# A change to a kernel

A Trainium2 kernel in raw Bass. Each change is traced through the code before it is run; then its result is given, and at the end why.

## The inputs

From the reference program:

~~~python
kernel_name = 'mk_decoder_postln_d1_seqx_r4_c090d8'
~~~

The reference program's inputs, by name, type and shape:

~~~text
x: float32 [4, 512, 512]
ctx_2048: float32 [4, 64, 512]
L0_attn_Wq: float32 [512, 512]
L0_attn_Wk: float32 [512, 512]
L0_attn_Wv: float32 [512, 512]
L0_attn_Wo: float32 [512, 512]
L0_xattn_ln_w: float32 [512]
L0_xattn_ln_b: float32 [512]
L0_xattn_wq: float32 [2048, 512]
L0_xattn_wq_scale: float32 []
L0_xattn_q_in_scale: float32 [512]
L0_xattn_wqx: float32 [2048, 512]
L0_xattn_wqx_scale: float32 []
L0_xattn_qx_in_scale: float32 [512]
L0_xattn_wk: float32 [1024, 512]
L0_xattn_wk_scale: float32 []
L0_xattn_k_in_scale: float32 [512]
L0_xattn_wv: float32 [1024, 512]
L0_xattn_wv_scale: float32 []
L0_xattn_v_in_scale: float32 [512]
L0_xattn_w_kv_x: float32 [2048, 512]
L0_xattn_qln_w: float32 [128]
L0_xattn_qln_b: float32 [128]
L0_xattn_kln_w: float32 [128]
L0_xattn_kln_b: float32 [128]
L0_xattn_qxln_w: float32 [128]
L0_xattn_qxln_b: float32 [128]
L0_xattn_kxln_w: float32 [128]
L0_xattn_kxln_b: float32 [128]
L0_xattn_wproj: float32 [512, 4096]
L0_xattn_proj_w_scale: float32 []
L0_xattn_proj_in_scale: float32 []
L0_xattn_proj_smooth: float32 [4096]
L0_ffn_w_gate_up: float32 [4096, 512]
L0_ffn_w_down: float32 [512, 2048]
~~~

## The kernel

This version passes the check below. Parts that the changes do not touch are left out, as marked.

~~~python
from contextlib import ExitStack
import concourse.bass as bass
from concourse import mybir
F32 = mybir.dt.float32
F16 = mybir.dt.float16
BF16 = mybir.dt.bfloat16
U16 = mybir.dt.uint16
ALU = mybir.AluOpType
ACT = mybir.ActivationFunctionType
AX = mybir.AxisListType
RADD = bass.bass_isa.ReduceOp.add
RMAX = bass.bass_isa.ReduceOp.max
P = 128
NB = 4
S = 512
D = 512
KT = D // P
ST = S // P
NG = 8
SC = 64
F = 2048
FT = F // P
EPS = 1e-5
# ... lines 24 to 27 left out
Q, QX, K, V = range(4)
WPART = ((Q,), (QX,), (K, V))
WCOL = {Q: 0, QX: 256, K: 512, V: 640}
# ... lines 31 to 33 left out
KVPART = ((0,), (1, 2), (3,), ())
# ... lines 35 to 37 left out
    def do(self, ins):
        ins.then_inc(self.sem, 1)
        self.n += 1
    def sync(self):
        self.eng.wait_ge(self.sem, self.base + self.n)
def build(nc, a, out):
    ctx = ExitStack()
    with ctx:
        def sem(name):
            return ctx.enter_context(nc.semaphore(name))
        def sb(stack, name, shape, dt=F32):
            return stack.enter_context(nc.sbuf_tensor(name, shape, dt))
        bank = [ctx.enter_context(nc.psum_tensor(f"bank{i}", [P, 512], F32)) for i in range(8)]
        S0, S1, T0, T1, OB, P0, P1, MB = bank
        SB_, TB_ = [S0, S1], [T0, T1]
        MBh = MB[:, :].bitcast(BF16)
        x1 = sb(ctx, "x1", [P, NB * ST, D])
# ... lines 55 to 70 left out
        pscale = sb(ctx, "pscale", [P, 1])
        smT = sb(ctx, "smT", [P, NG, 4])
        rsT = sb(ctx, "rsT", [P, NG, 4])
        cst = sb(ctx, "cst", [P, 6, 8])
        CPOW = cst[:, 4, 0:7]
# ... lines 76 to 80 left out
        winv = sb(ctx, "winv", [P, 2])
        bnB = sb(ctx, "bnB", [P, 7, 6])
        mvB = sb(ctx, "mvB", [P, 7, 2])
# ... lines 84 to 89 stand in the diff
        rstd = sb(ctx, "rstd", [P, ST])
        yb0 = sb(ctx, "yb0", [P, D], BF16)
        yb = sb(ctx, "yb", [P, 2, D], BF16)
        ymag = sb(ctx, "ymag", [P, D], BF16)
        yck = sb(ctx, "yck", [P, 2, D], BF16)
        ysum = sb(ctx, "ysum", [P, D], BF16)
# ... lines 96 to 98 left out
        Wq, Wk, Wv, Wo = (sb(stA, f"W{c}", [P, KT, D]) for c in "qkvo")
        xT = sb(stA, "xT", [P, 2, KT, S])
        qm = sb(stA, "qm", [P, ST, D])
        kA = sb(stA, "kA", [P, ST, D])
        vT = sb(stA, "vT", [P, KT, S])
        pA = sb(stA, "pA", [P, KT, D])
        xn = sb(stA, "xn", [P, ST, D])
# ... lines 106 to 110 left out
        stB = ExitStack()
        wst = sb(stB, "wst", [P, 2, KT, 256])
        whq = sb(stB, "whq", [P, 2, KT, 512], F16)
        wlq = sb(stB, "wlq", [P, 2, KT, 512], F16)
        whk = sb(stB, "whk", [P, KT, 256], F16)
        wlk = sb(stB, "wlk", [P, KT, 256], F16)
        wpst = sb(stB, "wpst", [P, 4, D])
# ... lines 118 to 124 stand in the diff
        kxr = sb(stB, "kxr", [P, P])
        VB = sb(stB, "VB", [P, 4, 256])
        kxn = sb(stB, "kxn", [P, P])
        qT = sb(stB, "qT", [P, 4, S])
        kT = sb(stB, "kT", [P, S])
        kxT = sb(stB, "kxT", [P, P])
        pr = sb(stB, "pr", [P, 2, S])
        prT = sb(stB, "prT", [P, 2, ST, 2, P])
        px = sb(stB, "px", [P, ST, 2, SC])
        pxT = sb(stB, "pxT", [P, ST, P])
        nmx = sb(stB, "nmx", [P, ST, 2])
        su = sb(stB, "su", [P, ST, 4])
        ri = sb(stB, "ri", [P, 2])
        xmx = sb(stB, "xmx", [P, ST, 2])
        rix = sb(stB, "rix", [P, ST, 2])
        cq = sb(stB, "cq", [P, 2, D], BF16)
        wa = sb(stB, "wa", [P, (W1 + W2)])
        stB.close()
# ... lines 143 to 156 left out
        yo = sb(stC, "yo", [P, 2, D])
# ... lines 158 to 165 left out
        names = """small_loaded x_loaded w_loadedq w_loadedk w_loadedv w_loadedo ctx_loaded
            wkx_loaded wpst_loaded
            ident_set insc_ready hlq_ready insc_max smax_ready gain_ready
            dve_own pool_own
            qA_made kA_made sA_made vA_made mA_made yA_made xA_turned
            qA_out kA_out pA_exp vA_out mA_out xA_out
# ... lines 172 to 178 stand in the diff
            xi_added xi_made xit_made xit_out gu_made silu_done h_made hr_added hb_ready ht_made ht_out dn_made y_ready
            varX_ready varY_ready rstdX_ready rstdY_ready yo_ready""".split()
# ... lines 181 to 186 left out
        TT = NB * NG
# ... lines 188 to 191 left out
        def split_weights(g, c, k):
            if c in (K, V):
                lo = WCOL[c] - WCOL[K]
                return whk[:, k, lo:lo + P], wlk[:, k, lo:lo + P]
            lo = WCOL[c]
            return whq[:, g % 2, k, lo:lo + 256], wlq[:, g % 2, k, lo:lo + 256]
        def staged(part, c, k):
            lo = WCOL[c] - WCOL[WPART[part % 3][0]]
# ... lines 200 to 203 left out
        def _(sp):
            def load_xT(b, slot):
                sp.dma_start(xT[:, slot], a["xT"][b].rearrange("(k p) n -> p k n", p=P)).then_inc(xt_loaded[slot], 16)
# ... lines 207 to 213 left out
            for b in range(NB):
                sp.dma_start(x1[:, b * ST:(b + 1) * ST], a["x"][b].rearrange("(t p) n -> p t n", p=P)).then_inc(s["x_loaded"], 16)
# ... lines 216 to 221 left out
            def load_proj(part):
                if part >= 2:
                    sp.wait_ge(s["wl_ready"], 2 * (part - 1))
                lo = WCOL[WPART[part % 3][0]]
                sp.dma_start(wst[:, part % 2], ktile(a["wcat"][part // 3])[:, :, lo:lo + 256]).then_inc(wst_loaded[part % 2], 16)
            def load_context(g):
                if g:
                    sp.wait_ge(s["kvx_made"], 2 * g)
                sp.dma_start(wkx[:], a["wkvx"][g].rearrange("(k p) n -> p k n", p=P)).then_inc(s["wkx_loaded"], 16)
# ... lines 231 to 234 left out
            def copy_vx(u):
                even, odd = (2 * u) % 4, (2 * u + 1) % 4
                sp.wait_ge(s["kvx_out"], u + 1)
# ... lines 238 to 268 left out
            sp.wait_ge(s["proj_q_made"], 4 * TT)
            sp.wait_ge(s["proj_kv_made"], 3 * TT)
# ... lines 271 to 292 left out
        def _(pe):
            mm = nc.tensor.matmul
# ... lines 295 to 306 left out
            def stage_a(b, slot, first):
                pe.wait_ge(xt_loaded[slot], 16 * (b // 2) + 16)
                if first:
                    pe.wait_ge(s["w_loadedq"], 16)
                for i in range(ST):
                    if not first:
                        pe.wait_ge(s["yA_added"], ST * b + (i + 1 - ST))
                    product(bank[i][:], lambda k: xT[:, slot, k, i * P:(i + 1) * P], lambda k: Wq[:, k, :]).then_inc(s["qA_made"], 1)
# ... lines 315 to 318 left out
                for i in range(ST):
                    pe.wait_ge(s["qA_out"], ST * b + i + 1)
                    product(bank[i][:], lambda k: xT[:, slot, k, i * P:(i + 1) * P], lambda k: Wk[:, k, :]).then_inc(s["kA_made"], 1)
# ... lines 322 to 328 left out
                for f in range(KT):
                    product(bank[f][:], lambda k: Wv[:, k, f * P:(f + 1) * P], lambda k: xT[:, slot, k, :]).then_inc(s["vA_made"], 1)
# ... lines 331 to 343 left out
            def project(dst, c, n, j):
                b = n % NB
                for k in range(KT):
                    for m, w in enumerate(split_weights(n // NB, c, k)):
                        ins = mm(dst, XQ[:, c, k, b * S + j * P:b * S + (j + 1) * P], w,
# ... lines 349 to 354 stand in the diff
                    ins = project(P0[:, 256 * i:256 * i + 256], c, n, j)
                ins.then_inc(s["proj_q_made"], 1)
            def proj_kv(n, part):
                if 3 * n + part:
                    pe.wait_ge(s["kv_out"], 3 * n + part)
                if n % NB == 0 and part == 0:
                    pe.wait_ge(s["wl_ready"], 6 * (n // NB) + 6)
                if part == 0:
                    pe.wait_ge(s["kvx_out"], n // 2 + 1)
                    if n >= 2:
                        pe.wait_ge(s["kxt_out"], (n - 1) // 2 + 1)
                for i, j in enumerate(KVPART[part]):
                    for c, lo in ((K, 0), (V, P)):
                        ins = project(P1[:, 256 * i + lo:256 * i + lo + P], c, n, j)
                ins.then_inc(s["proj_kv_made"], 1)
            def kvx(u):
                for k in range(KT):
                    ins = mm(P1[:, 0:256], cT[:, k, (u % 2) * P:(u % 2 + 1) * P], wkx[:, k, :], start=(k == 0), stop=(k == KT - 1))
                ins.then_inc(s["kvx_made"], 1)
            def turn_q(n, j):
                pe.wait_ge(s["nq_ready"], 4 * n + j + 1)
                for h in range(4):
# ... lines 377 to 389 stand in the diff
                n, st = T // ST, T % ST
# ... lines 391 to 396 stand in the diff
                if st == 0:
                    pe.wait_ge(s["pxt_out"], n + 1)
                    pe.wait_ge(s["vx_copied"], 32 * (n // 2) + 32)
                for h in range(2):
                    ins = mm(OB[:, (2 + h) * P:(3 + h) * P], VB[:, n % 4, h * P:(h + 1) * P], pxT[:, st, :], start=True, stop=True)
# ... lines 402 to 409 stand in the diff
            pe.wait_ge(s["xq_ready"], KT * (NB - 1))
            pe.wait_ge(s["ctx_loaded"], 16)
# ... lines 412 to 419 stand in the diff
                if j:
                    if j > 1:
                        pe.wait_ge(s["qt_out"], j - 1)
                    turn_q(0, j - 1)
            pe.wait_ge(s["qt_out"], 3)
            turn_k(0)
            turn_kx(0)
            def pair(g, b, first, last):
                n = 4 * g + b
                nxt = not (last and b == 3)
                for st in range(ST):
                    T = 4 * n + st
                    if st == 0:
                        pe.wait_ge(s["kt_out"], n + 1)
                    for h in range(2):
                        if T:
                            pe.wait_ge(s["exp_done"], 2 * T + (h - 1))
                        if h == 0:
                            pe.wait_ge(s["qt_out"], 4 * n + st + 1)
                        mm(SB_[h][:], qT[:, h, st * P:(st + 1) * P], kT[:, :], start=True, stop=True).then_inc(s["scores_made"], 1)
                    if st == 1:
                        pe.wait_ge(s["px_scaled"], n + 1)
                        pe.wait_ge(s["pt_out"], 2 * T - 1)
# ... lines 443 to 468 stand in the diff
                            pe.wait_ge(s["pxt_out"], n + 1)
                        elif T:
                            pe.wait_ge(s["pt_out"], 2 * T + (h - 1))
# ... lines 472 to 474 left out
                        if h == 0 and st == 0:
                            pe.wait_ge(s["qt_out"], 4 * n + 3)
                            turn_q(n, 3)
                        if h == 0 and st in (1, 2) and nxt:
                            if st == 1:
                                pe.wait_ge(s["xs_sub"], n + 1)
                            else:
                                pe.wait_ge(s["qt_out"], 4 * n + 4 + 1)
# ... lines 483 to 507 stand in the diff
                            for h in range(2):
                                ins = mm(MB[:, (t * 2 + h) * SC:(t * 2 + h + 1) * SC], qT[:, 2 + h, t * P:(t + 1) * P],
                                         kxT[:, (b % 2) * SC:(b % 2 + 1) * SC], start=True, stop=True)
                        ins.then_inc(s["xs_made"], 1)
# ... lines 512 to 520 stand in the diff
            for g in range(1, NG - 1):
                for b in range(NB):
                    pair(g, b, False, False)
            for b in range(NB):
# ... lines 525 to 531 stand in the diff
            def turn_x(t, par):
                pe.wait_ge(s["xi_made"], t + 1)
                if par or not (isinstance(t, int) and t == 0):
# ... lines 535 to 538 left out
            def gate_up(t, par, first):
                pe.wait_ge(s["xit_out"], t + 1)
                for j in range(4):
                    for half in range(2):
# ... lines 543 to 548 left out
                        col = half * F + j * D
# ... lines 550 to 571 left out
            pe.wait_ge(s["acc_done"], LT)
# ... lines 573 to 588 left out
        def _(act):
            act_f = nc.scalar.activation
            def copy(dst, src):
                return act_f(dst, src, ACT.Copy)
            def x_out(b):
                for k in range(KT):
# ... lines 595 to 597 left out
                    act_f(xL[:, k, :], bank[4 + k][:], ACT.Identity, bias=lnc[:, 1, k:k + 1], scale=lnc[:, 0, k:k + 1]).then_inc(s["xA_out"], 1)
            act.wait_ge(s["small_loaded"], 16 * 5)
            for b in range(NB):
                for i in range(ST):
                    act.wait_ge(s["qA_made"], ST * b + i + 1)
                    copy(qm[:, i, :], bank[i][:]).then_inc(s["qA_out"], 1)
                if b:
                    x_out(b - 1)
                for i in range(ST):
                    act.wait_ge(s["kA_made"], ST * b + i + 1)
                    copy(kA[:, i, :], bank[i][:]).then_inc(s["kA_out"], 1)
                for e in range(KT):
                    act.wait_ge(s["maxA_ready"], KT * b + e + 1)
                    act_f(pA[:, e, :], bank[4 + e][:], ACT.Exp, bias=mxA[:, e:e + 1], scale=0.25, accum_out=suA[:, e:e + 1]).then_inc(s["pA_exp"], 1)
                for f in range(KT):
                    act.wait_ge(s["vA_made"], KT * b + f + 1)
                    copy(vT[:, f, :], bank[f][:]).then_inc(s["vA_out"], 1)
                for f in range(KT):
                    act.wait_ge(s["mA_made"], KT * b + f + 1)
                    copy(qm[:, f, :], bank[4 + f][:]).then_inc(s["mA_out"], 1)
            x_out(NB - 1)
            def split_high(part, ks):
                act.wait_ge(wst_loaded[part % 2], 16 * (part // 2) + 16)
                for c in WPART[part % 3]:
                    for k in ks:
                        ins = act_f(split_weights(part // 3, c, k)[0], staged(part, c, k), ACT.Copy, scale=srel[:, c, k:k + 1])
                ins.then_inc(s["wh_ready"], 1)
            def rows_proj(g):
                act.wait_ge(s["wpst_loaded"], 16 * g + 16)
# ... lines 627 to 643 stand in the diff
                for half in range(2):
                    lo = half * SC
                    ins = copy(VB[lo:lo + SC, (2 * u + half) % 4, half * P:(half + 1) * P], P1[lo:lo + SC, P:2 * P])
                ins.then_inc(s["kvx_out"], 1)
            def qt_out(n, j):
                act.wait_ge(s["qt_made"], 4 * n + j + 1)
                for c in range(2):
                    ins = act_f(qT[:, 2 * c:2 * c + 2, j * P:(j + 1) * P], MB[:, c * 256:(c + 1) * 256].rearrange("p (h s) -> p h s", h=2),
                                ACT.Identity, scale=hlq[:, 2 * c:2 * c + 1], bias=hlq[:, 2 * c + 1:2 * c + 2])
                ins.then_inc(s["qt_out"], 1)
            def kt_out(n):
                act.wait_ge(s["kt_made"], n + 1)
                act_f(kT[:, :], MB[:, :], ACT.Identity, scale=hln[:, 2:3], bias=hln[:, 3:4]).then_inc(s["kt_out"], 1)
            def kxt_out(u):
                act.wait_ge(s["kxt_made"], u + 1)
                act_f(kxT[:, :], P1[:, 256:256 + P], ACT.Identity, scale=hln[:, 6:7], bias=hln[:, 7:8]).then_inc(s["kxt_out"], 1)
# ... lines 660 to 662 left out
            for part in range(3):
                split_high(part, (0, 1))
                split_high(part, (2, 3))
# ... lines 666 to 672 stand in the diff
            kxt_out(0)
            act.wait_ge(s["gain_ready"], 1)
            rows_proj(0)
            def sum_abs(g, b, n, first):
# ... lines 677 to 679 left out
                act_f(wa[:, 0:W1], wa[:, 0:W1], ACT.Abs, accum_out=asum[:, b, 0:1])
                act_f(wa[:, W1:W1 + W2], wa[:, W1:W1 + W2], ACT.Abs, accum_out=asum[:, b, 1:2]).then_inc(s["abs_made"], 1)
            def ob_out(T):
# ... lines 683 to 685 left out
                for c in range(4):
                    ins = act_f(yb[:, T % 2, c * P:(c + 1) * P], OB[:, c * P:(c + 1) * P], ACT.Copy, scale=rsT[:, T // 16, c:c + 1])
                ins.then_inc(s["ob_out"], 1)
            def pair(g, b, first, last):
                n = 4 * g + b
                nxt = not (last and b == 3)
                for st in range(ST):
                    T = 4 * n + st
                    for h in range(2):
                        act.wait_ge(s["max_ready"], 2 * T + h + 1)
                        if T:
                            act.wait_ge(s["pt_made"], 2 * T + (h - 1))
                        act_f(pr[:, h, :], SB_[h][:], ACT.Exp, bias=nmx[:, st, h:h + 1], accum_out=su[:, st, h:h + 1]).then_inc(s["exp_done"], 1)
# ... lines 699 to 712 stand in the diff
                            act.wait_ge(s["av_made"], T - 1)
                        copy(prT[:, st % 2, :, h, :], TB_[h][:].rearrange("p (t s) -> p t s", t=ST)).then_inc(s["pt_out"], 1)
                        if h == 0 and st == 0:
                            qt_out(n, 3)
                        if h == 0 and st in (1, 2) and nxt:
                            qt_out(n + 1, st - 1)
                        if h == 1 and st == 3 and nxt:
                            qt_out(n + 1, 2)
                    if st == 2:
                        if nxt and b % 2:
                            kxt_out((n + 1) // 2)
# ... lines 724 to 729 left out
                    if st == 0:
                        if nxt and b % 2:
                            kvx_out((n + 1) // 2)
# ... lines 733 to 739 stand in the diff
                for b in range(NB):
                    pair(g, b, False, False)
            for b in range(NB):
                pair(NG - 1, b, False, True)
            LT = 4 * TT
            ob_out(LT - 1)
            NT = NB * ST
            def xt_out(t, par):
                act.wait_ge(s["xit_made"], t + 1)
                copy(xiT[:, par, :, :], MBh[:, 0:512].rearrange("p (c s) -> p c s", c=4)).then_inc(s["xit_out"], 1)
            def xi_out(t, par):
                act.wait_ge(s["xi_added"], t + 1)
                if par or not (isinstance(t, int) and t == 0):
                    act.wait_ge(s["xit_made"], t)
                act_f(xib[:], xi[:], ACT.Copy, bias=-INT_ROUND).then_inc(s["xi_made"], 1)
            def silu(t, par, j, first=False):
# ... lines 756 to 758 left out
                act_f(hs[:, j % 2, :], bank[(2 * j) % 4][:], ACT.Silu, scale=am2[:, par, 0:1]).then_inc(s["silu_done"], 1)
            def hb_out(t, j, first):
# ... lines 761 to 763 left out
                act_f(hb[:, j * D:(j + 1) * D], hi_[:, j * D:(j + 1) * D], ACT.Copy, bias=-INT_ROUND).then_inc(s["hb_ready"], 1)
            def h_out(t, first):
                for u in range(2):
# ... lines 767 to 769 left out
                    copy(hT[:, 8 * u:8 * u + 8, :], bank[4 + u][:, :].bitcast(BF16).rearrange("p (c s) -> p c s", c=8)).then_inc(s["ht_out"], 1)
            for c in range(12):
                act.wait_ge(s["tern_scaled"], c + 1)
                act_f(tern(c), wch[:, c % NCH, :], ACT.Copy, bias=-INT_ROUND).then_inc(s["tern_int"], 1)
# ... lines 774 to 799 left out
        def _(dve):
# ... lines 801 to 840 left out
            v.tensor_scalar(geps[:], gain[:], EPS, None, ALU.mult).then_inc(s["hlq_ready"], 1)
            v.tensor_scalar(rsT[:, :, 0:2], rsT[:, :, 0:2], vgain[:, 0:1], None, ALU.mult).then_inc(s["gain_ready"], 1)
# ... lines 843 to 864 left out
            for b in range(NB):
# ... lines 866 to 868 left out
                for e in range(KT):
# ... lines 870 to 872 left out
                    v.tensor_scalar(mxA[:, e:e + 1], riA[:, e:e + 1], -0.25, None, ALU.mult).then_inc(s["maxA_ready"], 1)
                for e in range(KT):
# ... lines 875 to 877 left out
                    v.tensor_scalar(pA[:, e, :], pA[:, e, :], riA[:, e:e + 1], None, ALU.mult).then_inc(s["pA_scaled"], 1)
# ... lines 879 to 881 left out
                for i in range(ST):
                    dve.wait_ge(s["yA_made"], ST * b + i + 1)
                    v.tensor_tensor(x1[:, b * ST + i, :], bank[i][:], x1[:, b * ST + i, :], ALU.add).then_inc(s["yA_added"], 1)
                dve.wait_ge(s["yA_added"], ST * b + ST)
                ln_rows(lambda t: x1[:, b * ST + t, :], lambda t: x1[:, b * ST + t, :], None, False, 2 * b + 1)
                own.sync()
                ln_rows(lambda t: x1[:, b * ST + t, :], lambda t: xn[:, t, :], s["xn_ready"], True, 2 * b + 2)
            def split_low(part, half):
                dve.wait_ge(s["wh_ready"], 2 * part + half + 1)
                for c in WPART[part % 3]:
                    for k in (2 * half, 2 * half + 1):
                        wh, wl = split_weights(part // 3, c, k)
                        ins = v.scalar_tensor_tensor(out=wl, in0=staged(part, c, k), scalar=srel[:, c, k:k + 1],
# ... lines 895 to 903 stand in the diff
                        dve.wait_ge(s["kv_out"], 3 * n + j + 1)
                    v.bn_stats(bnB[:, 4 + i, :], KV[:, par, t, 0:P])
                    slots.append(4 + i)
                if j == 0 and n % 2 == 0:
                    dve.wait_ge(s["kvx_out"], n // 2 + 1)
                    v.bn_stats(bnB[:, 6, :], kxr[:, :])
                    slots.append(6)
                own.do(v.memset(pad[:], 0.0))
                own.sync()
# ... lines 913 to 928 stand in the diff
                    own.do(v.reciprocal(ri[:, h:h + 1], su[:, st, h:h + 1]))
                    own.sync()
                    v.tensor_scalar(pr[:, h, :], pr[:, h, :], ri[:, h:h + 1], None, ALU.mult).then_inc(s["pr_scaled"], 1)
            def round_terms(T):
                par = T % 2
                dve.wait_ge(s["ob_out"], T + 1)
                own.do(v.tensor_scalar(yb[:, par], yb[:, par], FP8_MAX, -FP8_MAX, ALU.min, ALU.max))
                own.sync()
                own.do(v.tensor_scalar(ymag[:].bitcast(U16), yb[:, par].bitcast(U16), 0x7F80, None, ALU.bitwise_and))
                own.sync()
                own.do(v.tensor_scalar(yck[:, par], ymag[:], FP8_TINY, FP8_ROUND, ALU.max, ALU.mult))
                own.sync()
                own.do(v.tensor_tensor(ysum[:], yb[:, par], yck[:, par], ALU.add))
                own.sync()
                if T >= 2:
                    dve.wait_ge(s["out_made"], T - 1)
                v.tensor_tensor(cq[:, par, :], ysum[:], yck[:, par], ALU.subtract).then_inc(s["cq_ready"], 1)
            def accumulate(T, slot):
                dve.wait_ge(s["out_made"], T + 1)
                v.scalar_tensor_tensor(out=x1[:, slot, :], in0=P0[:, :], scalar=pscale[:, 0:1], in1=x1[:, slot, :],
                                       op0=ALU.mult, op1=ALU.add).then_inc(s["acc_done"], 1)
            dve.wait_ge(s["yA_made"], ST * NB)
            dve.wait_ge(s["wh_ready"], 1)
            own.do(v.memset(mvB[:], 0.0))
            own.sync()
            for part in range(3):
                split_low(part, 0)
                split_low(part, 1)
            for j in range(4):
# ... lines 958 to 990 stand in the diff
                        xs = MB[:, :].rearrange("p (t h s) -> p t h s", h=2, t=ST)
                        own.do(v.tensor_reduce(xmx[:, :, :], xs, AX.X, ALU.max))
                        own.sync()
                        v.tensor_tensor(px[:].rearrange("p t h s -> p (t h) s"), MB[:, :].rearrange("p (u s) -> p u s", s=SC),
                                        xmx[:].rearrange("p t h -> p (t h)").unsqueeze(2).to_broadcast([P, 2 * ST, SC]),
                                        ALU.subtract).then_inc(s["xs_sub"], 1)
                        dve.wait_ge(s["xexp_done"], n + 1)
                        own.do(v.tensor_reduce(su[:, :, 2:4], px[:, :, :, :], AX.X, ALU.add))
                        own.sync()
                        own.do(v.reciprocal(rix[:], su[:, :, 2:4]))
                        own.sync()
                        v.tensor_tensor(px[:].rearrange("p t h s -> p (t h) s"), px[:].rearrange("p t h s -> p (t h) s"),
                                        rix[:].rearrange("p t h -> p (t h)").unsqueeze(2).to_broadcast([P, 2 * ST, SC]),
                                        ALU.mult).then_inc(s["px_scaled"], 1)
                        if nxt:
                            head_stats(n + 1, 0, (b + 1) % 2)
            for b in range(NB):
                pair(0, b, True, False)
            for g in range(1, NG - 1):
                for b in range(NB):
                    pair(g, b, False, False)
            for b in range(NB):
                pair(NG - 1, b, False, True)
            LT = 4 * TT
            dve.wait_ge(s["abs_added"], NG)
            v.tensor_reduce(asum2[:], asum1[:].rearrange("p b w -> p w b"), AX.X, ALU.add).then_inc(s["abs_ready"], 1)
            accumulate(LT - 3, 13)
            round_terms(LT - 1)
            accumulate(LT - 2, 14)
            dve.wait_ge(s["absum_ready"], 1)
            own.do(v.tensor_scalar(wsc[:, 0:1], asum3[:, 0:1], 1.0 / (2 * F * D), EPS, ALU.mult, ALU.max))
            own.do(v.tensor_scalar(wsc[:, 1:2], asum3[:, 1:2], 1.0 / (F * D), EPS, ALU.mult, ALU.max))
            own.sync()
            own.do(v.reciprocal(winv[:], wsc[:]))
            own.sync()
            accumulate(LT - 1, 15)
            dve.wait_ge(s["acc_done"], LT)
            NT = NB * ST
            def stats(src, slot, done):
                own.do(v.bn_stats(bnC[:, slot, :], src))
                own.sync()
                v.memset(padC[:], 0.0)
                v.bn_aggr(mvC[:, slot, :], bnC[:, slot, :]).then_inc(done, 1)
            def scales(par, w, wait=None):
                own.do(v.tensor_scalar(am[:, w, 1:2], am[:, w, 0:1], EPS, 1.0 / 127.0, ALU.max, ALU.mult))
                own.sync()
                own.do(v.reciprocal(am2[:, par, 2 + w:3 + w], am[:, w, 1:2]))
                own.do(v.tensor_scalar(am2[:, par, w:w + 1], am[:, w, 1:2], wsc[:, w:w + 1], None, ALU.mult))
                own.sync()
            def x_stats(t):
                stats(x1[:, t, :], 0, s["varX_ready"])
            def x_prepare(t, par):
# ... lines 1043 to 1051 left out
                v.tensor_scalar(xi[:], x1[:, t, :], am2[:, par, 2:3], INT_ROUND, ALU.mult, ALU.add).then_inc(s["xi_added"], 1)
            def h_make(t, par, j):
                dve.wait_ge(s["gu_made"], 8 * t + 2 * j + 2)
                dve.wait_ge(s["silu_done"], 4 * t + j + 1)
                v.scalar_tensor_tensor(out=hh[:, par, j * D:(j + 1) * D], in0=bank[(2 * j + 1) % 4][:], scalar=am2[:, par, 0:1],
                                       in1=hs[:, j % 2, :], op0=ALU.mult, op1=ALU.mult).then_inc(s["h_made"], 1)
# ... lines 1058 to 1062 left out
            def h_round(t, par, j, first):
                if not first:
                    dve.wait_ge(s["hb_ready"], 4 * t + (j - 3))
                v.tensor_scalar(hi_[:, j * D:(j + 1) * D], hh[:, par, j * D:(j + 1) * D], am2[:, par, 3:4], INT_ROUND,
                                ALU.mult, ALU.add).then_inc(s["hr_added"], 1)
            def y_make(t, par):
                dve.wait_ge(s["dn_made"], t + 1)
                v.scalar_tensor_tensor(out=y[:], in0=bank[6][:], scalar=am2[:, par, 1:2], in1=x1[:, t, :],
                                       op0=ALU.mult, op1=ALU.add).then_inc(s["y_ready"], 1)
                dve.wait_ge(s["y_ready"], t + 1)
                stats(y[:], 1, s["varY_ready"])
            def y_out(t, par, stores):
# ... lines 1075 to 1077 left out
                v.tensor_scalar(yo[:, par], y[:], mvC[:, 1, 0:1], rsC[:, 1:2], ALU.subtract, ALU.mult).then_inc(s["yo_ready"], 1)
            def tern_scale(c):
                w = 0 if c < 8 else 1
                dve.wait_ge(chunk_loaded[c % NCH], 16 * (c // NCH + 1))
                v.tensor_scalar(wch[:, c % NCH, :], wch[:, c % NCH, :], winv[:, w:w + 1], INT_ROUND, ALU.mult, ALU.add).then_inc(s["tern_scaled"], 1)
# ... lines 1083 to 1100 left out
            def two_tiles(turn, first, last):
                for par in range(2):
# ... lines 1103 to 1116 left out
                    if not f:
                        stores = turn + (par - 1)
                        y_out(t - 1, 1 - par, None if isinstance(turn, int) and stores == 0 else stores)
                    if not last and not (isinstance(t, int) and t + 3 >= NT):
# ... lines 1121 to 1131 left out
        def _(pool):
# ... lines 1133 to 1135 left out
                own.do(g.memset(m[:], 0.0))
            own.sync()
            for m in (identf, identb):
                g.affine_select(out=m[:], in_=m[:], compare_op=ALU.not_equal, fill=1.0, base=0, pattern=[[-1, P]],
                                channel_multiplier=1).then_inc(s["ident_set"], 1)
            for i, c in enumerate((32.0, 1.0 / P, EPS, 0.5, -0.5)):
                own.do(g.memset(cst[:, i, :], c))
            own.do(g.memset(asum1[:], 0.0))
            own.sync()
            pool.wait_ge(s["insc_max"], 1)
            g.partition_all_reduce(smax[:], smaxp[:], P, RMAX).then_inc(s["smax_ready"], 1)
            for i in range(2 * NB):
                pool.wait_ge(s["varA_ready"], i + 1)
                own.do(g.tensor_tensor(vE[:], mv[:, :, 1], cst[:, 2, 0:ST], ALU.add))
                own.sync()
                g.tensor_tensor(rstd[:], vE[:], cst[:, 4, 0:ST], ALU.pow).then_inc(s["rstdA_ready"], 1)
            def deviations(tile):
# ... lines 1153 to 1159 stand in the diff
                for st in range(ST):
                    T = 4 * n + st
                    if nxt:
# ... lines 1163 to 1179 left out
            def deviation(slot, var, count, done):
# ... lines 1181 to 1183 left out
                g.tensor_tensor(rsC[:, slot:slot + 1], vC[:, slot:slot + 1], cst[:, 4, 0:1], ALU.pow).then_inc(done, 1)
# ... lines 1185 to 1236 left out
~~~

## The check

Each version is built for the chip and then run in the instruction-level simulator with its race detector on. The run must end, and the outputs must be finite and agree with the reference within bounds. A version can fail by a data race, a semaphore race, a deadlock, NaN or inf, wrong values, a read of memory that it has not written, or a refusal by the build. The simulator fills memory that was never written with NaN and refuses most reads of bytes that still belong to an earlier tile.

## Change 1, to the kernel above

~~~diff
--- before.py
+++ after.py
@@ -84,6 +84,7 @@
         pad = sb(ctx, "pad", [P, 1])
         gvar = sb(ctx, "gvar", [P, 7])
         rdev = sb(ctx, "rdev", [P, 7])
+        nbias = sb(ctx, "nbias", [P, 4])
         mv = sb(ctx, "mv", [P, ST, 2])
         bnA = sb(ctx, "bnA", [P, ST, 6])
         vE = sb(ctx, "vE", [P, ST])
@@ -118,7 +119,6 @@
         wp = sb(stB, "wp", [P, 4, D], BF16)
         wkx = sb(stB, "wkx", [P, KT, 256])
         cT = sb(stB, "cT", [P, KT, NB * SC])
-        raw = sb(stB, "raw", [P, D])
         nq = sb(stB, "nq", [P, 2, D])
         KV = sb(stB, "KV", [P, 2, ST, 256])
         kn = sb(stB, "kn", [P, ST, P])
@@ -172,7 +172,7 @@
             maxA_ready pA_scaled yA_added varA_ready rstdA_ready xn_ready xq_ready
             scores_made proj_q_made proj_kv_made kvx_made av_made pt_made qt_made kt_made kxt_made
             xs_made pxt_made out_made
-            max_ready exp_done raw_out kv_out kvx_out qt_out kt_out kxt_out ob_out pt_out pxt_out xexp_done
+            max_ready exp_done kn_ready kv_out kvx_out qt_out kt_out kxt_out ob_out pt_out pxt_out xexp_done
             bn_ready stats_ready nq_ready pr_scaled xs_sub px_scaled cq_ready acc_done
             wh_ready wl_ready wp_ready vx_cleared vx_copied
             abs_loaded abs_made abs_added abs_ready absum_ready tern_scaled tern_int tern_made
@@ -349,6 +349,8 @@
                                  start=(k == 0 and m == 0), stop=(k == KT - 1 and m == 1))
                 return ins
             def proj_q(n, j):
+                if 4 * n + j:
+                    pe.wait_ge(s["nq_ready"], 4 * n + j)
                 for i, c in enumerate((Q, QX)):
                     if n % NB == 0 and j == 0:
                         pe.wait_ge(s["wl_ready"], 6 * (n // NB) + 2 * (i + 1))
@@ -377,13 +379,13 @@
                     ins = nc.tensor.transpose(MB[:, h * P:(h + 1) * P], nq[:, j % 2, h * P:(h + 1) * P], identf[:])
                 ins.then_inc(s["qt_made"], 1)
             def turn_k(n):
-                pe.wait_ge(s["nq_ready"], 4 * n + 3)
+                pe.wait_ge(s["kn_ready"], 3 * n + 3)
                 for t in range(ST):
                     ins = nc.tensor.transpose(MB[:, t * P:(t + 1) * P], kn[:, t, :], identf[:])
                 ins.then_inc(s["kt_made"], 1)
             def turn_kx(n):
                 pe.wait_ge(s["ident_set"], 2)
-                pe.wait_ge(s["nq_ready"], 4 * n + 1)
+                pe.wait_ge(s["kn_ready"], 3 * n + 1)
                 pe.wait_ge(s["kv_out"], 3 * n + 3)
                 nc.tensor.transpose(P1[:, 256:256 + P], kxn[:, :], identf[:]).then_inc(s["kxt_made"], 1)
             def av(T):
@@ -391,6 +393,8 @@
                 pe.wait_ge(s["pt_out"], 2 * T + 2)
                 if T:
                     pe.wait_ge(s["ob_out"], T)
+                if T >= 2:
+                    pe.wait_ge(s["acc_done"], T - 1)
                 for t in range(ST):
                     mm(OB[:, 0:2 * P], KV[:, n % 2, t, P:2 * P], prT[:, st % 2, t, :, :].rearrange("p h s -> p (h s)"),
                        start=(t == 0), stop=(t == ST - 1))
@@ -402,8 +406,9 @@
                 ins.then_inc(s["av_made"], 1)
             def project_out(T):
                 pe.wait_ge(s["cq_ready"], T + 1)
+                pe.wait_ge(s["ob_out"], min(T + 2, 4 * TT))
                 for c in range(4):
-                    ins = mm(P0[:, :], cq[:, T % 2, c * P:(c + 1) * P], wp[:, c, :], start=(c == 0), stop=(c == 3))
+                    ins = mm(OB[:, :], cq[:, T % 2, c * P:(c + 1) * P], wp[:, c, :], start=(c == 0), stop=(c == 3))
                 ins.then_inc(s["out_made"], 1)
             pe.wait_ge(s["xA_out"], KT * NB)
             pe.wait_ge(s["yA_added"], ST * NB)
@@ -412,8 +417,6 @@
             pe.wait_ge(s["wkx_loaded"], 16)
             kvx(0)
             for j in range(4):
-                if j:
-                    pe.wait_ge(s["raw_out"], j)
                 if j < 3:
                     proj_kv(0, j)
                 proj_q(0, j)
@@ -443,26 +446,22 @@
                         for t in range(ST):
                             ins = nc.tensor.transpose(T0[:, t * P:(t + 1) * P], px[:, t, :, :].rearrange("p h c -> p (h c)"), identf[:])
                         ins.then_inc(s["pxt_made"], 1)
-                    def next_proj():
-                        if T >= 3:
-                            pe.wait_ge(s["acc_done"], T - 2)
-                        if st < 3:
-                            proj_kv(n + 1, st)
-                        pe.wait_ge(s["raw_out"], 4 * n + 4 + st)
-                        proj_q(n + 1, st)
-                    if nxt and st in (1, 3):
-                        next_proj()
+                    if nxt and st in (1, 2):
+                        proj_kv(n + 1, st)
                     if T:
                         av(T - 1)
-                    if nxt and st == 2:
-                        next_proj()
+                    if nxt and st:
+                        proj_q(n + 1, st)
+                    if nxt and st == 0 and b % 2 == 0:
+                        proj_kv(n + 1, 0)
+                    if nxt and st == 0 and b % 2:
+                        pe.wait_ge(s["kv_out"], 3 * n + 3)
+                        if b == 3:
+                            pe.wait_ge(s["wkx_loaded"], 16 * g + 32)
+                        kvx((n + 1) // 2)
                     if nxt and st == 3:
                         pe.wait_ge(s["qt_out"], 4 * n + 4 + 2)
                         turn_k(n + 1)
-                    if st == 0 and T >= 2:
-                        pe.wait_ge(s["acc_done"], T - 2)
-                        pe.wait_ge(s["raw_out"], 4 * n + 4)
-                        project_out(T - 2)
                     for h in range(2):
                         pe.wait_ge(s["pr_scaled"], 2 * T + h + 1)
                         if st == 1 and h == 0:
@@ -483,25 +482,14 @@
                             turn_q(n + 1, st - 1)
                     if st == 2 and nxt and b % 2:
                         turn_kx(n + 1)
-                    if st and T >= 2:
+                    if T >= 2:
                         if b == 0 and st == 2:
                             pe.wait_ge(s["wp_ready"], g + 1)
-                        if T >= 3:
-                            pe.wait_ge(s["acc_done"], T - 2)
-                        pe.wait_ge(s["raw_out"], 4 * n + 4 + (st + 1 if nxt else 0))
                         project_out(T - 2)
                     if st == 3 and nxt:
                         pe.wait_ge(s["kt_out"], n + 2)
                         turn_q(n + 1, 2)
                     if st == 0:
-                        if nxt:
-                            if b % 2:
-                                pe.wait_ge(s["kv_out"], 3 * n + 3)
-                                if b == 3:
-                                    pe.wait_ge(s["wkx_loaded"], 16 * g + 32)
-                                kvx((n + 1) // 2)
-                            else:
-                                proj_kv(n + 1, 0)
                         pe.wait_ge(s["qt_out"], 4 * n + 4)
                         pe.wait_ge(s["kxt_out"], n // 2 + 1)
                         for t in range(ST):
@@ -512,9 +500,6 @@
                         if nxt:
                             if b % 2:
                                 proj_kv(n + 1, 0)
-                            if T >= 2:
-                                pe.wait_ge(s["acc_done"], T - 1)
-                            pe.wait_ge(s["raw_out"], 4 * n + 4)
                             proj_q(n + 1, 0)
             for b in range(NB):
                 pair(0, b, True, False)
@@ -525,7 +510,6 @@
                 pair(NG - 1, b, False, True)
             LT = 4 * TT
             av(LT - 1)
-            pe.wait_ge(s["acc_done"], LT - 2)
             project_out(LT - 2)
             pe.wait_ge(s["acc_done"], LT - 1)
             project_out(LT - 1)
@@ -627,17 +611,16 @@
                 for c in range(4):
                     ins = copy(wp[:, c, :], wpst[:, c, :])
                 ins.then_inc(s["wp_ready"], 1)
-            def raw_kv(n, j, par):
-                act.wait_ge(s["proj_q_made"], 4 * n + j + 1)
-                if not (isinstance(n, int) and 4 * n + j == 0):
-                    act.wait_ge(s["nq_ready"], 4 * n + j)
-                copy(raw[:, :], P0[:, :]).then_inc(s["raw_out"], 1)
-                kv_copy(n, j, par)
-            def kv_copy(n, part, par):
-                if KVPART[part]:
-                    act.wait_ge(s["proj_kv_made"], 3 * n + part + 1)
-                    lo, hi = KVPART[part][0], KVPART[part][-1] + 1
-                    copy(KV[:, par, lo:hi, :].rearrange("p t c -> p (t c)"), P1[:, 0:256 * (hi - lo)]).then_inc(s["kv_out"], 1)
+            def q_norm(n, j):
+                act.wait_ge(s["stats_ready"], 4 * n + j + 1)
+                for h in range(4):
+                    ins = act_f(nq[:, j % 2, h * P:(h + 1) * P], P0[:, h * P:(h + 1) * P], ACT.Identity,
+                                scale=rdev[:, h:h + 1], bias=nbias[:, h:h + 1])
+                ins.then_inc(s["nq_ready"], 1)
+            def kv_copy(n, part):
+                act.wait_ge(s["proj_kv_made"], 3 * n + part + 1)
+                lo, hi = KVPART[part][0], KVPART[part][-1] + 1
+                copy(KV[:, n % 2, lo:hi, :].rearrange("p t c -> p (t c)"), P1[:, 0:256 * (hi - lo)]).then_inc(s["kv_out"], 1)
             def kvx_out(u):
                 act.wait_ge(s["kvx_made"], u + 1)
                 copy(kxr[:, :], P1[:, 0:P])
@@ -666,7 +649,9 @@
             act.wait_ge(s["vx_cleared"], 1)
             kvx_out(0)
             for j in range(4):
-                raw_kv(0, j, 0)
+                if j < 3:
+                    kv_copy(0, j)
+                    q_norm(0, j)
                 if j:
                     qt_out(0, j - 1)
             kt_out(0)
@@ -699,14 +684,16 @@
                     if st == 1:
                         act.wait_ge(s["pxt_made"], n + 1)
                         copy(pxT[:, :, :].rearrange("p t s -> p (t s)"), T0[:, :]).then_inc(s["pxt_out"], 1)
-                    if nxt and st in (1, 3):
-                        raw_kv(n + 1, st, (b + 1) % 2)
+                    if st == 0:
+                        q_norm(n, 3)
+                    elif nxt:
+                        q_norm(n + 1, st - 1)
+                    if nxt and st in (1, 2):
+                        kv_copy(n + 1, st)
                     if T:
                         ob_out(T - 1)
                     if nxt and st == 3:
                         kt_out(n + 1)
-                    if nxt and st == 2:
-                        raw_kv(n + 1, st, (b + 1) % 2)
                     for h in range(2):
                         act.wait_ge(s["pt_made"], 2 * T + h + 1)
                         if h == 0 and T >= 2:
@@ -733,7 +720,7 @@
                         act.wait_ge(s["xs_sub"], n + 1)
                         act_f(px[:, :, :, :], px[:, :, :, :], ACT.Exp).then_inc(s["xexp_done"], 1)
                         if nxt:
-                            raw_kv(n + 1, 0, (b + 1) % 2)
+                            kv_copy(n + 1, 0)
             for b in range(NB):
                 pair(0, b, True, False)
             for g in range(1, NG - 1):
@@ -895,9 +882,9 @@
                                                      in1=wh, op0=ALU.mult, op1=ALU.subtract)
                 ins.then_inc(s["wl_ready"], 1)
             def head_stats(n, j, par):
-                dve.wait_ge(s["raw_out"], 4 * n + j + 1)
+                dve.wait_ge(s["proj_q_made"], 4 * n + j + 1)
                 for h in range(4):
-                    v.bn_stats(bnB[:, h, :], raw[:, h * P:(h + 1) * P])
+                    v.bn_stats(bnB[:, h, :], P0[:, h * P:(h + 1) * P])
                 slots = list(range(4))
                 for i, t in enumerate(KVPART[j]):
                     if i == 0:
@@ -913,16 +900,13 @@
                 for h in slots:
                     ins = v.bn_aggr(mvB[:, h, :], bnB[:, h, :])
                 ins.then_inc(s["bn_ready"], 1)
-            def head_norm(n, j, par):
+            def k_norm(n, j, par):
                 dve.wait_ge(s["stats_ready"], 4 * n + j + 1)
                 if j == 0 and n % 2 == 0:
                     v.tensor_scalar(kxn[:, :], kxr[:, :], mvB[:, 6, 0:1], rdev[:, 6:7], ALU.subtract, ALU.mult)
                 for i, t in enumerate(KVPART[j]):
-                    v.tensor_scalar(kn[:, t, :], KV[:, par, t, 0:P], mvB[:, 4 + i, 0:1], rdev[:, 4 + i:5 + i], ALU.subtract, ALU.mult)
-                for h in range(4):
-                    ins = v.tensor_scalar(nq[:, j % 2, h * P:(h + 1) * P], raw[:, h * P:(h + 1) * P], mvB[:, h, 0:1], rdev[:, h:h + 1],
-                                          ALU.subtract, ALU.mult)
-                ins.then_inc(s["nq_ready"], 1)
+                    ins = v.tensor_scalar(kn[:, t, :], KV[:, par, t, 0:P], mvB[:, 4 + i, 0:1], rdev[:, 4 + i:5 + i], ALU.subtract, ALU.mult)
+                ins.then_inc(s["kn_ready"], 1)
             def scale_rows(T, st):
                 for h in range(2):
                     dve.wait_ge(s["exp_done"], 2 * T + h + 1)
@@ -958,33 +942,27 @@
                 quant_x(NB - 1, j)
                 head_stats(0, j, 0)
                 if j < 3:
-                    head_norm(0, j, 0)
+                    k_norm(0, j, 0)
             def pair(g, b, first, last):
                 n = 4 * g + b
                 nxt = not (last and b == 3)
                 for st in range(ST):
                     T = 4 * n + st
-                    if T >= 3 and st != 1:
+                    if T >= 3:
                         accumulate(T - 3, (4 * b + st - 3) % 16)
                     for h in range(2):
                         dve.wait_ge(s["scores_made"], 2 * T + h + 1)
                         v.tensor_reduce(nmx[:, st, h:h + 1], SB_[h][:], AX.X, ALU.max, negate=True).then_inc(s["max_ready"], 1)
-                    if st == 0:
-                        head_norm(n, 3, b % 2)
-                    elif nxt:
-                        head_norm(n + 1, st - 1, (b + 1) % 2)
+                    if nxt and st:
+                        k_norm(n + 1, st - 1, (b + 1) % 2)
                     scale_rows(T, st)
-                    if nxt and st in (1, 3):
-                        head_stats(n + 1, st, (b + 1) % 2)
                     if T:
                         round_terms(T - 1)
-                    if nxt and st == 2:
+                    if nxt and st:
                         head_stats(n + 1, st, (b + 1) % 2)
                     if b < 3 and not last and st == 3:
                         split_low(3 * (g + 1) + b, 0)
                     if st == 0:
-                        if T >= 2:
-                            accumulate(T - 2, (4 * b - 2) % 16)
                         if b and not last:
                             split_low(3 * (g + 1) + b - 1, 1)
                         dve.wait_ge(s["xs_made"], n + 1)
@@ -1153,7 +1131,12 @@
                 pool.wait_ge(s["bn_ready"], tile + 1)
                 own.do(g.tensor_tensor(gvar[:], mvB[:, :, 1], geps[:], ALU.add))
                 own.sync()
-                g.tensor_tensor(rdev[:], gvar[:], CPOW, ALU.pow).then_inc(s["stats_ready"], 1)
+                if tile:
+                    pool.wait_ge(s["nq_ready"], tile)
+                own.do(g.tensor_tensor(rdev[:], gvar[:], CPOW, ALU.pow))
+                own.sync()
+                g.scalar_tensor_tensor(out=nbias[:], in0=mvB[:, 0:4, 0], scalar=-1.0, in1=rdev[:, 0:4],
+                                       op0=ALU.mult, op1=ALU.mult).then_inc(s["stats_ready"], 1)
             def pair(gr, b, first, last):
                 n = 4 * gr + b
                 nxt = not (last and b == 3)
~~~

### Trace

1. Diff, in order.
 - SBUF: `nbias` [P,4] is added, `raw` [P,512] removed.
 - Semaphore `raw_out` goes, `kn_ready` comes.
 - `proj_q`: new wait `nq_ready >= 4n+j` before writing P0.
 - `turn_k`, `turn_kx`: waits move to `kn_ready`.
 - `av`: new wait `acc_done >= T-1`.
 - `project_out`: waits `ob_out`, and writes OB instead of P0.
 - PE prologue and pair: `raw_out` and `acc_done` waits removed; projections reordered.
 - ACT: `raw_kv` becomes `q_norm` (P0 to nq) and `kv_copy`.
 - DVE: `head_stats` reads P0; `head_norm` becomes `k_norm`; `accumulate` calls are now uniform at T-3.
 - Pool: waits `nq_ready`, then computes `nbias` from mvB and rdev.

2. New operands. ACT `q_norm` reads PSUM P0 with [P,1] fp32 SBUF scale and bias, which ScalarE allows. DVE `bn_stats` has one PSUM input. Pool `scalar_tensor_tensor` uses only mvB, rdev and nbias, all SBUF. The Trainium skill names no rule against that op on GpSimd; some build risk stays. `nbias` is written before `stats_ready`, and every `q_norm` waits on `stats_ready >= 4n+j+1`, so it is never read unwritten. The value is P0·rdev − mean·rdev, the same normalisation.

3. Prologue. PE: kv0, q0, kv1 (`kv_out>=1`), q1 (`nq_ready>=1`), turn_q(0,0), kv2, q2, turn_q(0,1) after `qt_out>=1`, q3 (`nq_ready>=3`), turn_q(0,2). ACT: kv_copy0, q_norm0, kv_copy1, q_norm1, qt_out0, kv_copy2, q_norm2, qt_out1, qt_out2. DVE gives `kn_ready` 1, 2, 3. `turn_k(0)` needs 3 and `turn_kx(0)` needs 1. No cycle. Tile 3 remains for `q_norm(0,3)` at T=0.

4. Is mvB overwritten while Pool forms `nbias`? Tiles 0 to 2 of each n are followed by `k_norm`, which waits on `stats_ready`. Tile 3 has no such DVE wait now. The next `head_stats(n+1,0)` waits `proj_q_made >= 4n+5`; that `proj_q` waits `nq_ready >= 4n+4`, from `q_norm(n,3)`, which waits `stats_ready >= 4n+4`. Pool has finished by then. The chain closes it.

5. Is rdev or nbias rewritten under a reader? ACT's reads are covered by Pool's `nq_ready >= tile`. DVE's `k_norm` reads precede the next tile's `bn_ready` on the FIFO DVE queue, and `own.sync()` lies between. Pool's pow-to-nbias dependence has `own.sync()`. Ordered.

6. nq slots. `q_norm(n+1,1)` at st=2 writes slot 1, last read by turn_q(n,3), whose `qt_out(n,3)` ACT finished at st=0. `q_norm(n+1,2)` writes slot 0 after `qt_out(n+1,0)` at st=1. `q_norm(n,3)` writes slot 1 after `qt_out(n,1)`. `q_norm(n+1,0)` follows `qt_out(n,2)`. All are ordered.

7. Steady trip, n=1, st=1, T=5. DVE first needs `out_made>=3` for `accumulate(2)`; `project_out(2)` stood at PE T=4 and needed `cq_ready>=3`, made by DVE at T=3. PE `av(4)` needs `ob_out>=4` (ACT at T=4) and `acc_done>=3` (that accumulate). `proj_q(2,1)` needs `nq_ready>=9`, from `q_norm(2,0)` on ACT before `ob_out(4)`. `project_out(3)` needs `ob_out>=5`. DVE `head_stats` comes after `round_terms(4)`. No cycle. Tail: `project_out(126)` needs `ob_out>=128`, given by `ob_out(LT-1)`; `project_out(127)` has min(129,128)=128 and `acc_done>=127`. It ends.

8. P1 at odd b. `kvx` writes after `kv_out >= 3n+3`; the following `proj_kv(n+1,0)` waits `kvx_out`. At even b, `proj_kv(n+1,0)` waits `kv_out` as well. `P1` columns 256 onward are guarded by `kxt_out` at part 0. Ordered.

9. Who reads what `project_out` now writes? The new line is `mm(OB[:, :], cq[...], wp[...])`. The reader is `accumulate`: `dve.wait_ge(s["out_made"], T + 1)`, then `in0=P0[:, :]`. This definition is printed in the unchanged part, between the `scale_rows` hunk and the next one, and no hunk touches it. The hunks' starts also leave no room: 958−913=45 before, 942−900=42 after, and the hunk itself shrinks by 3. OB and P0 are distinct: `S0, S1, T0, T1, OB, P0, P1, MB = bank`. So `accumulate` reads query projections, and the output projection in OB is only overwritten.

10. Does that misplaced read race first with PE? At T=3 `accumulate(0)` reads P0. The last writer, `proj_q(1,2)` at T=2, precedes `project_out(0)` on PE; matmuls complete in program order by the Trainium skill's TensorE page, and `out_made>=1` is awaited. The next writer, `proj_q(1,3)`, follows `av(2)`, which waits `acc_done>=1`. Case st=0: `proj_q(n+1,0)` follows `project_out(T-2)`, but DVE's `head_stats(n+1,0)` waits on it before `accumulate(T-2)` at T+1. At the end no later projection exists. No PE race.

11. With ACT's read of P0 (bank conflicts count reads too, per the PSUM page)? `q_norm` at T follows exp at T, which waits `max_ready`, issued after `accumulate(T-3)`. In the other direction, `accumulate(T-2)` waits `out_made` of `project_out(T-2)`, which waits `ob_out>=T`; ACT gives that after `q_norm` in T. Ordered both ways.

12. OB itself: `av(T-1)`, then `ob_out(T-1)`, then `project_out(T-2)` after `ob_out>=T`, then the next `av` in PE order. No conflict.

13. Values. x1 receives `P0 * pscale + x1`, with P0 holding four heads of raw Q/QX: for T=0 the projection of (1,2). These are written, finite numbers, unrelated to the attention output. All 128 accumulates are affected, and the following layer norm would not remove the difference. Nothing in this makes NaN.

14. Weighing: waits complete and accesses appear ordered, but the attention contribution is certainly wrong on every schedule. The forecast is finite wrong values; small residual risks are the Pool operation at build and a race in unseen lines.

Verdict before the run: it gives wrong values (chance of passing: 3 in 100).

### Result

The version was refused by the build.

~~~text
ValueError: I-24967: Engine Pool is invalid for TensorScalarPtr instruction. Must be DVE. A scalar_tensor_tensor runs only on the Vector engine (DVE), and the compiler refuses the program. Use nc.vector.scalar_tensor_tensor
  line 1217, in kernel: build(nc, aps, out)
  line 1109, in build: @block.gpsimd
  line 1153, in _: deviations(j)
  line 1138, in deviations: g.scalar_tensor_tensor(out=nbias[:], in0=mvB[:, 0:4, 0], scalar=-1.0, in1=rdev[:, 0:4],
~~~

## Trying a fix

The message says that a `scalar_tensor_tensor` becomes a TensorScalarPtr instruction, which Pool may not run. Its line 1138, reached from `deviations(j)` at line 1153, is the new `g.scalar_tensor_tensor(out=nbias[:], ...)`; step 2 left this only as a build risk. The other printed calls of that op are on DVE. A repair can form -mean·rdev with `tensor_tensor`, the op Pool already uses there. Row 4 of `cst` holds -0.5, so (mean·rdev)·(-0.5), added to itself, gives the value exactly negated. Staying on Pool keeps `nbias` before `stats_ready` and behind `nq_ready`. The refusal also hid step 9's fault: `project_out` fills `OB`, while `accumulate` still has `in0=P0[:, :]`. That operand has to follow the move.

~~~diff
--- before.py
+++ after.py
@@ -930,5 +930,5 @@
             def accumulate(T, slot):
                 dve.wait_ge(s["out_made"], T + 1)
-                v.scalar_tensor_tensor(out=x1[:, slot, :], in0=P0[:, :], scalar=pscale[:, 0:1], in1=x1[:, slot, :],
+                v.scalar_tensor_tensor(out=x1[:, slot, :], in0=OB[:, :], scalar=pscale[:, 0:1], in1=x1[:, slot, :],
                                        op0=ALU.mult, op1=ALU.add).then_inc(s["acc_done"], 1)
             dve.wait_ge(s["yA_made"], ST * NB)
@@ -1136,6 +1136,9 @@
                 own.do(g.tensor_tensor(rdev[:], gvar[:], CPOW, ALU.pow))
                 own.sync()
-                g.scalar_tensor_tensor(out=nbias[:], in0=mvB[:, 0:4, 0], scalar=-1.0, in1=rdev[:, 0:4],
-                                       op0=ALU.mult, op1=ALU.mult).then_inc(s["stats_ready"], 1)
+                own.do(g.tensor_tensor(nbias[:], mvB[:, 0:4, 0], rdev[:, 0:4], ALU.mult))
+                own.sync()
+                own.do(g.tensor_tensor(nbias[:], nbias[:], cst[:, 4, 0:4], ALU.mult))
+                own.sync()
+                g.tensor_tensor(nbias[:], nbias[:], nbias[:], ALU.add).then_inc(s["stats_ready"], 1)
             def pair(gr, b, first, last):
                 n = 4 * gr + b
~~~

Pool now runs only `tensor_tensor` on [P,4] SBUF operands, with `own.sync()` between dependent steps, and signals `stats_ready` after the last. `accumulate(T)` reads `OB` after `out_made`; the next writer, `av(T+2)`, waits `acc_done >= T+1`, which that read supplies, and the tail's `acc_done` wait covers the last product. The two extra own counts per tile, the in-place add and races resting on left-out Pool or ACT lines are the risk, a modest one. Chance of passing: 84 in 100.

The patched version failed with a data race.

~~~text
PsumBankConflict: PSUM bank conflict (core 0): PE WRITE(bank6) and the earlier Activation READ(bank6) both use PSUM bank 6, partitions 0-31, and nothing orders them: the earlier instruction is Activation instruction #138 and engine PE is only synchronized with Activation instructions through #137. Two engines may not access one 2048-byte PSUM bank within the same 32-partition quadrant at the same time, reads included and whether or not their bytes overlap (here partitions 0-127 on Activation and 0-127 on PE): the bank is one single-ported RAM per partition and the hardware does not arbitrate. On trn2 the NEFF runs to completion and NRT reports TRAINIUM_NC_ERROR_TYPE_PSUM_COLLISION (NRT_EXEC_COMPLETED_WITH_ERR, code 1004), a colliding read can return corrupted data and a colliding Activation or DVE write is mostly dropped; measured for every pairing of a PE write, an Activation read or write and a DVE read or write in one block, clean across quadrants and across banks. Order the two with a semaphore wait, or put them on different banks. (neuron-cc's scheduler fences such pairs, in a p
~~~

### A second try, on top of the first

The first fault is gone: the build passes and a race it hid shows. `bank6` is `P1`. ACT runs `kt_out(0)`, then `kxt_out(0)`, which reads P1[:, 256:256 + P]. PE at T=0 has waited `kt_out >= 1`, which fits the message's #137, leaving `kxt_out(0)` as #138. The change moved `proj_kv(1, 0)` ahead of the `pr_scaled` waits, which had ordered it after exp and so after that read. Its own waits, `kv_out >= 3` and `kvx_out >= 1`, cover earlier ACT work; the `kxt_out` wait starts only at n >= 2. The formula (n - 1) // 2 + 1 gives 1 at n=1, the missing count, so widening the condition suffices and keeps the new order. From n=2 on it holds already. `kvx(1)` follows `kv_out >= 6`, after that same read.

~~~diff
--- before.py
+++ after.py
@@ -364,5 +364,5 @@
                 if part == 0:
                     pe.wait_ge(s["kvx_out"], n // 2 + 1)
-                    if n >= 2:
+                    if n:
                         pe.wait_ge(s["kxt_out"], (n - 1) // 2 + 1)
                 for i, j in enumerate(KVPART[part]):
~~~

`proj_kv(1, 0)` now waits `kxt_out >= 1`, signalled by the very read that raced. It cannot deadlock: `kxt_out(0)` needs only `turn_kx(0)`, which PE issues in the prologue. Later calls keep their counts, and the moved `kvx` stays behind `kv_out`. The remaining risk is another hidden fault, in bank ordering or in left-out ACT and Pool lines; the retraced `P0` and `OB` chains hold, so it weighs moderately. Chance of passing: 83 in 100.

The patched version passed the check.

The pass bears out the second try's reading: the only new edit was the wait, and the race is gone. It does not test the `OB` operand or the Pool hunk alone, and the patched version was not run on a chip. The patch cures the faults. It gives up only the overlap of `proj_kv(1, 0)` with `kxt_out(0)`, and it takes three Pool operations, two products and one sum, for `nbias` where the change had one. No further printed place needs mending.

## Why change 1 failed

The rule for the refusal comes from the build's message: a `scalar_tensor_tensor` runs only on the Vector engine. It is a rule of engine and instruction kind, so neither SBUF operands nor waits can satisfy it. Before the change `deviations` ended in `g.tensor_tensor(rdev[:], gvar[:], CPOW, ALU.pow)`, and no printed Pool line used the fused operation.

The second fault falls under the bank rule of the Trainium skill's PSUM page: two engines may not access one bank in the same quadrant at the same time, disjoint columns included. Each PE write to `P1` that follows `turn_kx` therefore has to be ordered after ACT's read of the turned context keys. Before the change, the place of the first `proj_kv(n+1, 0)` in the trip supplied that order, and the guard `if n >= 2` could leave it out. Once the call moved, the guard had to supply it.

On a chip. The build refuses this version, so no program exists and nothing reaches a chip.

The trace in hindsight. Step 2 left the deciding question open. It quoted the Pool `scalar_tensor_tensor`, checked that "mvB, rdev and nbias" are all SBUF, and kept only "some build risk". The signs were printed: the passing kernel's shown `scalar_tensor_tensor` calls are all on `v`, while shown Pool arithmetic is `g.tensor_tensor`. That pattern is evidence, not proof; the message states the rule.

Step 9's fault is real in the code: `accumulate` read `P0` while `project_out` wrote `OB`. No run showed its wrong values, because the build refused the version first and the first try already mended the operand. The patched version reads `OB[:, :]`.

Step 8 is false where it ends in "Ordered." It takes `kxt_out` to guard part 0 at every n, but for n = 1 the guard `if n >= 2` skips that wait. The first try's run reported a race on `P1`, and it went away with `if n:`.

Step 14 inherits step 8's error, since it says that accesses appear ordered. It also forecasts wrong values where the build refused the program.

To carry over. When a change adds a fused arithmetic call to Pool, check that the engine accepts that instruction kind before checking its operands and ordering; here `scalar_tensor_tensor` is refused there, whereas `tensor_tensor` builds. When a change moves a call earlier, evaluate its guards at the first trip too, since the old place may have supplied the order that a guard skips.
